# Reordering at both ends of the edge loop: the first unit's order on the tensor, scalar and vector engines, quarter-wise clearing of one accumulator table, and the first loads of the final sums

A Trainium2 kernel in raw Bass, reviewed for correctness before it was run.

## The reference

~~~python
import numpy as np
import jax
import jax.numpy as jnp
def _softmax(x, axis=-1):
    return jax.nn.softmax(x, axis=axis)
def _gelu(x):
    return jax.nn.gelu(x, approximate=True)
def _silu(x):
    return jax.nn.silu(x)
def _sigmoid(x):
    return jax.nn.sigmoid(x)
def _layernorm(x, axis=-1, eps=1e-05):
    m = jnp.mean(x, axis=axis, keepdims=True)
    v = jnp.var(x, axis=axis, keepdims=True)
    return (x - m) / jnp.sqrt(v + eps)
def _scatter_add(tgt, idx, src, axis=0):
    return tgt.at[idx].add(src)
def _segment_sum(src, seg, n):
    return jax.ops.segment_sum(src, seg, n)
kernel_name = 'mk_gnn_preln_d1_gnn_r8_4055bd'
def setup_inputs(seed: int=0):
    np.random.seed(seed)
    _w = jnp.asarray
    def _rec_inputs():
        import jax
        import jax.numpy as jnp
        _gk = jax.random.key(seed)
        x = -0.000202 + 1 * jax.random.normal(jax.random.fold_in(_gk, 1), (6250, 64), jnp.float32)
        src = jax.random.randint(jax.random.fold_in(_gk, 2), (200000,), 0, 6250, jnp.int32)
        dst = jax.random.randint(jax.random.fold_in(_gk, 3), (200000,), 0, 6250, jnp.int32)
        _o = jnp.argsort(dst, stable=True)
        src = src[_o]
        dst = dst[_o]
        edge_attr_64 = jax.random.uniform(jax.random.fold_in(_gk, 12), (200000, 64), jnp.float32, 0.0, 1)
        return (x, src, dst, edge_attr_64)
    x, src, dst, edge_attr_64 = _rec_inputs()
    def _L0_gnn_setup():
        import jax, jax.numpy as jnp
        import numpy as np
        N, E, D, K = (12500, 156250, 64, 64)
        key = jax.random.key(seed)
        ks = jax.random.split(key, 12)
        s = 1.0 / np.sqrt(D)
        return {'x': jax.random.normal(ks[0], (N, D), dtype=jnp.float32), 'i': jax.random.randint(ks[1], (E,), 0, N), 'j': jax.random.randint(ks[2], (E,), 0, N), 'rbf': jax.random.uniform(ks[3], (E, K), dtype=jnp.float32), 'Wf1': jax.random.uniform(ks[4], (D, K), jnp.float32, -s, s), 'bf1': jax.random.uniform(ks[5], (D,), jnp.float32, -s, s), 'Wf2': jax.random.uniform(ks[6], (D, D), jnp.float32, -s, s), 'bf2': jax.random.uniform(ks[7], (D,), jnp.float32, -s, s), 'Wl': jax.random.uniform(ks[8], (D, D), jnp.float32, -s, s), 'bl': jax.random.uniform(ks[9], (D,), jnp.float32, -s, s), 'gamma': jnp.ones((D,), jnp.float32), 'beta': jnp.zeros((D,), jnp.float32)}
    _L0_gnn_all = _L0_gnn_setup()
    _L0_gnn_in = {k: v for k, v in _L0_gnn_all.items() if k in ('Wf1', 'bf1', 'Wf2', 'bf2', 'Wl', 'bl', 'gamma', 'beta')}
    del _L0_gnn_all
    return {'x': x, 'src': src, 'dst': dst, 'edge_attr_64': edge_attr_64, 'L0_gnn_Wf1': _L0_gnn_in['Wf1'], 'L0_gnn_bf1': _L0_gnn_in['bf1'], 'L0_gnn_Wf2': _L0_gnn_in['Wf2'], 'L0_gnn_bf2': _L0_gnn_in['bf2'], 'L0_gnn_Wl': _L0_gnn_in['Wl'], 'L0_gnn_bl': _L0_gnn_in['bl'], 'L0_gnn_gamma': _L0_gnn_in['gamma'], 'L0_gnn_beta': _L0_gnn_in['beta']}
def reference(x, src, dst, edge_attr_64, L0_gnn_Wf1, L0_gnn_bf1, L0_gnn_Wf2, L0_gnn_bf2, L0_gnn_Wl, L0_gnn_bl, L0_gnn_gamma, L0_gnn_beta):
    import jax
    import jax.numpy as jnp
    def _L0_gnn_ref(x, i, j, rbf, Wf1, bf1, Wf2, bf2, Wl, bl, gamma, beta):
        import jax, jax.numpy as jnp
        import numpy as np
        N, E, D, K = (12500, 156250, 64, 64)
        Wxh = x @ Wl.T + bl
        h = jax.nn.silu(rbf @ Wf1.T + bf1)
        f_ij = h @ Wf2.T + bf2
        msg = f_ij * Wxh[j]
        agg = jax.ops.segment_sum(msg, i, num_segments=x.shape[0])
        y = x + agg
        mu = jnp.mean(y, axis=-1, keepdims=True)
        var = jnp.var(y, axis=-1, keepdims=True)
        return (y - mu) * jax.lax.rsqrt(var + 1e-05) * gamma + beta
    h = jnp.maximum(_layernorm(x, axis=-1), 0.0)
    x = x + _L0_gnn_ref(h, src, dst, edge_attr_64, L0_gnn_Wf1, L0_gnn_bf1, L0_gnn_Wf2, L0_gnn_bf2, L0_gnn_Wl, L0_gnn_bl, L0_gnn_gamma, L0_gnn_beta)
    return x
_drawn_inputs = setup_inputs
def setup_inputs(seed=0):
    import zlib
    import numpy as np
    out = dict(_drawn_inputs(seed))
    spreads = {'L0_gnn_gamma': (1.0, 0.2), 'L0_gnn_beta': (0.0, 0.1)}
    factors = {}
    for name, (base, spread) in spreads.items():
        noise = np.random.default_rng([zlib.crc32(name.encode()), seed]).standard_normal(out[name].shape)
        drawn = base * np.exp(spread * noise) if base else spread * noise
        out[name] = jnp.asarray(drawn.astype(out[name].dtype))
    for name, factor in factors.items():
        out[name] = (out[name] * factor).astype(out[name].dtype)
    return out
~~~

## The kernel before

This version passed the check below.

~~~python
from contextlib import ExitStack
import concourse.bass as bass
from concourse import mybir
ALU = mybir.AluOpType
ACT = mybir.ActivationFunctionType
AX_X = mybir.AxisListType.X
F32 = mybir.dt.float32
I32 = mybir.dt.int32
I16 = mybir.dt.int16
BF16 = mybir.dt.bfloat16
U32 = mybir.dt.uint32
P = 128
D = 64
NODES = 6250
EDGES = 200000
TILES = 8
UNIT = TILES * P
HALF = UNIT // 2
CHUNKS = TILES // 2
QUAD = 4
UNITS = QUAD * (-(-EDGES // (QUAD * UNIT)))
QUADS = UNITS // QUAD
BLOCKS = UNITS // 2
FEW = TILES // 2
W = -(-(NODES + P) // P)
W += W % 2
ROWS = W * P
EPS = 1e-5
BATCH = 8
C_IDENT, C_MASK, C_SPARE, C_PLACE = 0, P, 2 * P, 2 * P + 1
CONST_COLS = C_PLACE + 1
V_W1, V_W2, V_WL, V_GAMMA, V_BETA, V_BL, V_B1 = 0, P, 2 * P, 3 * P, 3 * P + D, 3 * P + 2 * D, 3 * P + 3 * D
VALUE_COLS = V_B1 + 1
THIRDS = 3
def scatters(g):
    held = [j for j in range(TILES) if g * UNIT + (j % 2) * HALF + (j // 2) * P < EDGES]
    few = g < QUAD - 1 or g >= UNITS - QUAD
    return [(j, j % FEW if few else j) for j in held]
def landings(a, g):
    return 16 * sum(to == a for before in range(g) for _, to in scatters(before))
def build(nc, x_in, attr_in, index_in, rows_in, third_in, const_in, value_in, b2_in, out):
    with ExitStack() as ctx:
        def sb(name, shape, dt=F32):
            return ctx.enter_context(nc.sbuf_tensor(name, shape, dt))
        def psum(name, cols=512):
            return ctx.enter_context(nc.psum_tensor(name, [P, cols], F32))
        def sem(name):
            return ctx.enter_context(nc.semaphore(name))
        def pair(make):
            return [make(u) for u in range(2)]
        rows_dram = nc.dram_tensor("id_rows", (UNITS, 2 * TILES * P), I16, kind="Internal").ap()
        wxh_dram = nc.dram_tensor("wxh_rows", (ROWS, D), F32, kind="Internal").ap()
        sums_dram = [nc.dram_tensor(f"sums{j}", (ROWS, D), F32, kind="Internal").ap() for j in range(TILES)]
        x = sb("x", [P, W, D])
        h = sb("h", [P, W, D])
        work = sb("work", [P, W, D])
        square = sb("square", [P, W, D])
        zeros = sb("zeros", [P, W * D])
        stat = sb("stat", [P, 4, W])
        hT = pair(lambda u: sb(f"hT{u}", [P, 512]))
        const = sb("const", [P, CONST_COLS])
        value = sb("value", [P, VALUE_COLS])
        b2 = sb("b2", [THIRDS, D])
        third = sb("third", [THIRDS, THIRDS])
        ones16 = sb("ones16", [THIRDS, P], BF16)
        b2_part = sb("b2_part", [THIRDS, D], BF16)
        b2_rest = sb("b2_rest", [THIRDS, D])
        b2_sum = sb("b2_sum", [THIRDS, D])
        b2_row = sb("b2_row", [THIRDS, D])
        b2_thirds = sb("b2_thirds", [THIRDS, D], BF16)
        ids = sb("ids", [BLOCKS, 2, 2 * TILES, P], I32)
        ids16 = sb("ids16", [BLOCKS, 2, 2 * TILES, P], I16)
        dst_first = sb("dst_first", [BLOCKS, 2])
        dst_span = sb("dst_span", [BLOCKS, 3, 2])
        dst_far = sb("dst_far", [BLOCKS, 1])
        scattered = sb("scattered", [1, 1], I32)
        window_rows = sb("window_rows", [P, 2, BLOCKS])
        eps = sb("eps", [P, 1])
        silu_first = sb("silu_first", [P, 1])
        attr = pair(lambda u: sb(f"attr{u}", [P, HALF]))
        index = pair(lambda u: sb(f"index{u}", [P, 2 * TILES], I32))
        rows = pair(lambda u: sb(f"rows{u}", [P, 2 * TILES, P], I16))
        window = pair(lambda u: sb(f"window{u}", [P, D]))
        onehot = pair(lambda u: sb(f"onehot{u}", [P, TILES, P]))
        src = pair(lambda u: sb(f"src{u}", [P, TILES]))
        hidden = pair(lambda u: sb(f"hidden{u}", [P, HALF]))
        gathered = pair(lambda u: sb(f"gathered{u}", [P, TILES, D]))
        msg = pair(lambda u: sb(f"msg{u}", [P, TILES, D]))
        last_match = pair(lambda u: sb(f"last_match{u}", [P, TILES, P]))
        matches = pair(lambda u: sb(f"matches{u}", [P, TILES]))
        spare = pair(lambda u: sb(f"spare{u}", [P, TILES]))
        target = [sb(f"target{q}", [P, TILES], U32) for q in range(QUAD)]
        summed = [sb(f"summed{q}", [P, TILES, D]) for q in range(QUAD)]
        parts = pair(lambda u: sb(f"parts{u}", [P, FEW, BATCH, D]))
        more = [square[:], zeros[:].rearrange("p (w d) -> p w d", d=D)] + [sb(f"more{k}", [P, W, D])[:] for k in range(2)]
        side = pair(lambda u: sb(f"side{u}", [P, BATCH, D]))
        ps_hidden = psum("ps_hidden")
        ps_filter = psum("ps_filter")
        ps_sum = psum("ps_sum")
        ps_gather = psum("ps_gather")
        ps_turn = pair(lambda s: psum(f"ps_turn{s}"))
        ps_first = psum("ps_first")
        ps_far = psum("ps_far")
        ident = const[:, C_IDENT:C_IDENT + P]
        mask = const[:, C_MASK:C_MASK + P]
        spare_row = const[:, C_SPARE:C_SPARE + 1]
        place = const[:, C_PLACE:C_PLACE + 1]
        w1 = value[:, V_W1:V_W1 + P]
        w2 = value[:, V_W2:V_W2 + P]
        wl = value[:, V_WL:V_WL + P]
        gamma = value[:, V_GAMMA:V_GAMMA + D]
        beta = value[:, V_BETA:V_BETA + D]
        b1 = value[:, V_B1:V_B1 + 1]
        bl = value[:, V_BL:V_BL + D]
        x_loaded = pair(lambda u: sem(f"x_loaded{u}"))
        const_loaded = sem("const_loaded")
        zeros_ready = sem("zeros_ready")
        eps_ready = sem("eps_ready")
        ln_step = sem("ln_step")
        centred = sem("centred")
        squared = sem("squared")
        variance = sem("variance")
        deviation = sem("deviation")
        h_ready = sem("h_ready")
        h_turned = sem("h_turned")
        silu_table = sem("silu_table")
        hT_ready = sem("hT_ready")
        wxh_done = sem("wxh_done")
        wxh_ready = sem("wxh_ready")
        wxh_stored = sem("wxh_stored")
        ids_loaded = sem("ids_loaded")
        ids16_ready = sem("ids16_ready")
        rows_stored = sem("rows_stored")
        pool_step = sem("pool_step")
        b2_loaded = sem("b2_loaded")
        b2_ready = sem("b2_ready")
        x_beta_done = sem("x_beta_done")
        window_rows_ready = sem("window_rows_ready")
        first_ready = sem("first_ready")
        first_spread = sem("first_spread")
        far_ready = sem("far_ready")
        far_turned = sem("far_turned")
        way_ready = sem("way_ready")
        rows_loaded = pair(lambda u: sem(f"rows_loaded{u}"))
        window_loaded = pair(lambda u: sem(f"window_loaded{u}"))
        onehot_built = pair(lambda u: sem(f"onehot_built{u}"))
        picked = pair(lambda u: sem(f"picked{u}"))
        picked_copied = pair(lambda u: sem(f"picked_copied{u}"))
        attr_loaded = pair(lambda u: sem(f"attr_loaded{u}"))
        index_loaded = pair(lambda u: sem(f"index_loaded{u}"))
        mlp1_done = pair(lambda u: sem(f"mlp1_done{u}"))
        silu_done = pair(lambda u: sem(f"silu_done{u}"))
        src_ready = pair(lambda u: sem(f"src_ready{u}"))
        match_built = pair(lambda u: sem(f"match_built{u}"))
        spare_done = sem("spare_done")
        target_ready = pair(lambda u: sem(f"target_ready{u}"))
        filter_done = pair(lambda u: sem(f"filter_done{u}"))
        gather_done = pair(lambda u: sem(f"gather_done{u}"))
        load_go = sem("load_go")
        window_go = sem("window_go")
        gather_go = sem("gather_go")
        scatter_go = sem("scatter_go")
        msg_done = sem("msg_done")
        sum_done = pair(lambda u: sem(f"sum_done{u}"))
        sum_copied = sem("sum_copied")
        earlier_landed = sem("earlier_landed")
        cleared = [sem(f"cleared{a}") for a in range(TILES)]
        settled = [sem(f"settled{a}") for a in range(TILES)]
        more_loaded = [sem(f"more_loaded{k}") for k in range(TILES - FEW)]
        more_added = sem("more_added")
        parts_loaded = pair(lambda u: sem(f"parts_loaded{u}"))
        whole_done = sem("whole_done")
        side_done = sem("side_done")
        y_done = sem("y_done")
        normal_done = sem("normal_done")
        out_ready = sem("out_ready")
        out_stored = sem("out_stored")
        def node_rows(t):
            return t.rearrange("(p w) d -> p w d", p=P)
        BATCHES = [slice(w0, min(w0 + BATCH, W)) for w0 in range(0, W, BATCH)]
        QUARTERS = [slice(w0, min(w0 + 13, W)) for w0 in range(0, W, 13)]
        HALVES = [slice(0, 26), slice(26, W)]
        def size(part):
            return (part.stop - part.start) * D
        def flat(t):
            return t.rearrange("p w d -> p (w d)")
        def run_units(eng, step):
            for t in range(QUAD):
                step(t, 0)
            with eng.Fori(0, QUADS - 2) as r:
                for t in range(QUAD, 2 * QUAD):
                    step(t, r)
            for t in range(UNITS - QUAD, UNITS):
                step(t, 0)
        def uses(t, r):
            return 2 * r + t // 2
        def later_quad(t, r):
            return t >= QUAD or not isinstance(r, int)
        def clear(eng, a, part=slice(0, W)):
            eng.dma_start(node_rows(sums_dram[a])[:, part], zeros[:].rearrange("p (w d) -> p w d", d=D)[:, part]
                          ).then_inc(cleared[a], 16)
        def choose(eng, edges):
            eng.wait_ge(way_ready, 1)
            indirect = eng.value_load(scattered[0:1, 0:1], min_val=0, max_val=1)
            with eng.If(indirect == 0):
                edges(True)
            with eng.Else():
                edges(False)
        block = ctx.enter_context(nc.Block())
        @block.sync
        def _(sp):
            for u in range(2):
                sp.dma_start(x[:, HALVES[u]], node_rows(x_in)[:, HALVES[u]]).then_inc(x_loaded[u], 16)
            sp.dma_start(ids[:], rows_in).then_inc(ids_loaded, 16)
            def load(t, r=0):
                u, g = t % 2, QUAD * r + t
                sp.dma_start(index[u][:], index_in[g]).then_inc(index_loaded[u], 16)
                sp.dma_start(attr[u][:], attr_in[g]).then_inc(attr_loaded[u], 16)
            def load_rows(t, r=0):
                u, g = t % 2, QUAD * r + t
                sp.dma_start(rows[u][:].rearrange("p j e -> p (j e)"),
                             rows_dram[bass.ds(g, 1)].to_broadcast([P, 2 * TILES * P])).then_inc(rows_loaded[u], 16)
            def buffers_free(t, r, windowed):
                u, n = t % 2, uses(t, r)
                if not windowed:
                    sp.wait_ge(gather_done[u], 16 * TILES * n)
                sp.wait_ge(src_ready[u], n)
                sp.wait_ge(match_built[u], n)
                sp.wait_ge(mlp1_done[u], n)
                sp.sem_inc(load_go, 1)
            def load_window(t, r=0):
                u, n = t % 2, uses(t, r)
                sp.wait_ge(index_loaded[u], 16 * (n + 1))
                sp.wait_ge(picked[u], n)
                sp.sem_inc(window_go, 1)
                first = sp.value_load(index[u][0:1, TILES:TILES + 1], min_val=0, max_val=NODES - 1)
                sp.dma_start(window[u][:], wxh_dram[bass.ds(first, P), :]).then_inc(window_loaded[u], 16)
            load(0)
            load(1)
            sp.wait_ge(zeros_ready, 1)
            clear(sp, 0)
            sp.wait_ge(ids16_ready, 2)
            sp.dma_start(rows_dram.rearrange("(b u) e -> b (u e)", u=2),
                         ids16[:].rearrange("b u j e -> b (u j e)")).then_inc(rows_stored, 16)
            clear(sp, 1)
            sp.wait_ge(rows_stored, 16)
            load_rows(0)
            load_rows(1)
            for n, part in enumerate(BATCHES):
                sp.wait_ge(wxh_ready, n + 1)
                sp.dma_start(node_rows(wxh_dram)[:, part], square[:, part]).then_inc(wxh_stored, 16)
            sp.wait_ge(wxh_stored, 16 * len(BATCHES))
            def edges(windowed):
                if windowed:
                    load_window(0)
                    load_window(1)
                for a in range(2, FEW):
                    clear(sp, a)
                def step(t, r):
                    buffers_free(t, r, windowed)
                    load(t, r)
                    load_rows(t, r)
                    if windowed:
                        load_window(t, r)
                for t in range(2, 2 * QUAD):
                    step(t, 0)
                    if t - 2 < TILES - FEW:
                        for n, part in enumerate(QUARTERS):
                            sp.wait_ge(scatter_go, len(QUARTERS) * (t - 2) + n + 1)
                            clear(sp, FEW + t - 2, part)
                with sp.Fori(0, QUADS - 2) as r:
                    for t in range(2 * QUAD, 3 * QUAD):
                        step(t, r)
            choose(sp, edges)
            for a in range(FEW, TILES):
                sp.wait_ge(settled[a], landings(a, UNITS))
            piece = 0
            for k, a in enumerate(range(FEW, TILES)):
                for part in QUARTERS:
                    pace = 3 * piece // 2
                    sp.wait_ge(settled[pace % FEW], landings(pace % FEW, UNITS - QUAD) + 16 * (pace // FEW + 1))
                    sp.dma_start(more[k][:, part], node_rows(sums_dram[a])[:, part]).then_inc(more_loaded[k], 16)
                    piece += 1
            for a in range(FEW):
                sp.wait_ge(settled[a], landings(a, UNITS))
            for n, part in enumerate(BATCHES):
                if n >= 2:
                    sp.wait_ge(whole_done, n - 1)
                    sp.wait_ge(side_done, n - 1)
                for a in range(FEW):
                    sp.dma_start(parts[n % 2][:, a, 0:part.stop - part.start], node_rows(sums_dram[a])[:, part]
                                 ).then_inc(parts_loaded[n % 2], 16)
        @block.gpsimd
        def _(pool):
            steps = [0]
            def then_next(ins):
                steps[0] += 1
                ins.then_inc(pool_step, 1)
                pool.wait_ge(pool_step, steps[0])
            nc.gpsimd.memset(eps[:], EPS).then_inc(eps_ready, 1)
            nc.gpsimd.memset(ones16[:], 1.0).then_inc(b2_ready, 1)
            nc.gpsimd.memset(zeros[:], 0.0).then_inc(zeros_ready, 1)
            def b2_split():
                pool.wait_ge(b2_loaded, 32)
                rest = b2[:]
                then_next(nc.gpsimd.memset(b2_sum[:], 0.0))
                for n in range(THIRDS):
                    then_next(nc.gpsimd.tensor_copy(b2_part[:], rest))
                    if n < THIRDS - 1:
                        then_next(nc.gpsimd.tensor_tensor(b2_rest[:], rest, b2_part[:], ALU.subtract))
                        rest = b2_rest[:]
                    then_next(nc.gpsimd.tensor_scalar(b2_row[:], b2_part[:], third[:, n:n + 1], None, ALU.mult))
                    then_next(nc.gpsimd.tensor_tensor(b2_sum[:], b2_sum[:], b2_row[:], ALU.add))
                nc.gpsimd.tensor_copy(b2_thirds[:], b2_sum[:]).then_inc(b2_ready, 1)
            b2_split()
            pool.wait_ge(ids_loaded, 16)
            nc.gpsimd.tensor_copy(ids16[:, 1], ids[:, 1]).then_inc(ids16_ready, 1)
            pool.wait_ge(centred, len(HALVES))
            pool.wait_ge(const_loaded, 32)
            nc.gpsimd.tensor_tensor(x[:], x[:], beta.rearrange("p (o d) -> p o d", o=1).to_broadcast([P, W, D]),
                                    ALU.add).then_inc(x_beta_done, 1)
            def gather(t, r):
                u, n = t % 2, uses(t, r)
                pool.wait_ge(index_loaded[u], 16 * (n + 1))
                pool.wait_ge(sum_done[u], n)
                pool.sem_inc(gather_go, 1)
                for j in range(TILES):
                    pool.indirect_dma_start(
                        gathered[u][:, j], None, wxh_dram,
                        bass.IndirectOffsetOnAxis(ap=index[u][:, TILES + j:TILES + j + 1].bitcast(U32), axis=0),
                    ).then_inc(gather_done[u], 16)
            def scatter(t, r):
                u, slot = t % 2, t % QUAD
                pool.wait_ge(target_ready[u], uses(t, r) + 1)
                pool.wait_ge(sum_copied, QUAD * r + t + 1)
                tiles = scatters(t)
                taken = [0] * TILES
                for k, (j, a) in enumerate(tiles):
                    if t < QUAD:
                        pool.wait_ge(cleared[a], 16 if a < FEW else 16 * len(QUARTERS))
                    pool.wait_ge(settled[a], 16 * QUAD * r + landings(a, t) + 16 * taken[a])
                    taken[a] += 1
                    pool.sem_inc(scatter_go if k < len(tiles) - 1 else earlier_landed, 1)
                    pool.indirect_dma_start(
                        sums_dram[a], bass.IndirectOffsetOnAxis(ap=target[slot][:, j:j + 1], axis=0),
                        summed[slot][:, j], None, compute_op=ALU.add).then_inc(settled[a], 16)
            pool.wait_ge(wxh_stored, 16 * len(BATCHES))
            def edges(windowed):
                def step(t, r):
                    if not windowed:
                        if t == 0:
                            gather(0, 0)
                        if t + 1 < UNITS:
                            gather(t + 1, r)
                    scatter(t, r)
                run_units(pool, step)
            choose(pool, edges)
            def finish(n):
                part = BATCHES[n]
                cols = part.stop - part.start
                pool.wait_ge(normal_done, n + 1)
                then_next(nc.gpsimd.tensor_tensor(work[:, part], work[:, part],
                                                  gamma.rearrange("p (o d) -> p o d", o=1)
                                                  .to_broadcast([P, cols, D]), ALU.mult))
                nc.gpsimd.tensor_tensor(work[:, part], work[:, part], x[:, part], ALU.add).then_inc(out_ready, 1)
            pool.wait_ge(x_beta_done, 1)
            for n, part in enumerate(BATCHES):
                cols = part.stop - part.start
                pool.wait_ge(parts_loaded[n % 2], 16 * FEW * (n // 2 + 1))
                if n >= 2:
                    pool.wait_ge(y_done, n - 1)
                nc.gpsimd.tensor_tensor(side[n % 2][:, 0:cols], parts[n % 2][:, 2, 0:cols],
                                        parts[n % 2][:, 3, 0:cols], ALU.add).then_inc(side_done, 1)
                if n >= 2:
                    finish(n - 2)
            finish(len(BATCHES) - 2)
            finish(len(BATCHES) - 1)
        def project(pe, n):
            cols = size(BATCHES[n])
            pe.wait_ge(hT_ready, n + 1)
            if n >= 2:
                pe.wait_ge(wxh_ready, n - 1)
            for k in range(cols // P):
                last = nc.tensor.matmul([ps_hidden, ps_filter][n % 2][:, k * P:(k + 1) * P],
                                        hT[n % 2][:, k * P:(k + 1) * P], wl, start=True, stop=True)
            last.then_inc(wxh_done, 1)
        def enter_unit(pe, t, r=0):
            u, b = t % 2, uses(t, r)
            pe.wait_ge(attr_loaded[u], 16 * (b + 1))
            pe.wait_ge(silu_done[1 - u], b + u)
            nc.tensor.matmul(ps_hidden[:], w1, attr[u][:], start=True, stop=True).then_inc(mlp1_done[u], 1)
        def middle_of_unit(pe, t, r, windowed):
            u, b, g = t % 2, uses(t, r), QUAD * r + t
            if windowed:
                pe.wait_ge(picked_copied[1 - u], b + u)
                pe.wait_ge(window_loaded[u], 16 * (b + 1))
                pe.wait_ge(onehot_built[u], b + 1)
                for j in range(TILES):
                    last = nc.tensor.matmul(ps_gather[:, j * D:(j + 1) * D], onehot[u][:, j], window[u][:],
                                            start=True, stop=True)
                last.then_inc(picked[u], 1)
            pe.wait_ge(msg_done, g)
            nc.tensor.matmul(ps_filter[:].rearrange("p (j d) -> p j d", d=D), ones16[:],
                             b2_thirds[:].rearrange("k (o d) -> k o d", o=1).to_broadcast([THIRDS, TILES, D]),
                             start=True, stop=False)
            pe.wait_ge(silu_done[u], b + 1)
            for k in range(CHUNKS):
                last = nc.tensor.matmul(ps_filter[:, k * P:(k + 1) * P], hidden[u][:, k * P:(k + 1) * P], w2,
                                        start=False, stop=(k == CHUNKS - 1))
            last.then_inc(filter_done[u], 1)
        def leave_unit(pe, t, r=0):
            u, b, g = t % 2, uses(t, r), QUAD * r + t
            pe.wait_ge(sum_copied, g)
            pe.wait_ge(msg_done, g + 1)
            pe.wait_ge(match_built[u], b + 1)
            for j in range(TILES):
                last = nc.tensor.matmul(ps_sum[:, j * D:(j + 1) * D], last_match[u][:, j], msg[u][:, j],
                                        start=True, stop=True)
            last.then_inc(sum_done[u], 1)
        @block.tensor
        def _(pe):
            pe.wait_ge(const_loaded, 32)
            pe.wait_ge(first_ready, 1)
            for u in range(2):
                last = nc.tensor.transpose(ps_first[:, u * BLOCKS:(u + 1) * BLOCKS],
                                           dst_first[:, u:u + 1].to_broadcast([BLOCKS, P]),
                                           ident[0:BLOCKS, 0:BLOCKS])
            last.then_inc(first_spread, 1)
            for n, part in enumerate(BATCHES):
                pe.wait_ge(h_ready, n + 1)
                if n >= 2:
                    pe.wait_ge(hT_ready, n - 1)
                for k in range(size(part) // P):
                    last = nc.tensor.transpose(ps_turn[n % 2][:, k * P:(k + 1) * P],
                                               flat(h[:, part.start + 2 * k:part.start + 2 * k + 2, :]), ident)
                last.then_inc(h_turned, 1)
                if n >= 1:
                    project(pe, n - 1)
            project(pe, len(BATCHES) - 1)
            pe.wait_ge(far_ready, 1)
            nc.tensor.transpose(ps_far[0:1, 0:BLOCKS], dst_far[:], ident[0:BLOCKS, 0:BLOCKS]).then_inc(far_turned, 1)
            pe.wait_ge(b2_ready, 2)
            pe.wait_ge(wxh_ready, len(BATCHES))
            pe.wait_ge(window_rows_ready, 1)
            pe.wait_ge(way_ready, 1)
            def edges(windowed):
                def step(t, r):
                    if t == 0:
                        enter_unit(pe, 0)
                    if t == 1:
                        leave_unit(pe, 0)
                    middle_of_unit(pe, t, r, windowed)
                    if t >= 2:
                        leave_unit(pe, t - 1, r)
                    if t + 1 < UNITS:
                        enter_unit(pe, t + 1, r)
                run_units(pe, step)
                leave_unit(pe, UNITS - 1)
            choose(pe, edges)
            for n, part in enumerate(BATCHES):
                cols = size(part)
                if n >= 2:
                    pe.wait_ge(y_done, n - 1)
                pe.wait_ge(more_added, n + 1)
                total = [ps_hidden, ps_filter][n % 2][:, 0:cols]
                nc.tensor.matmul(total, ident, flat(h[:, part]), start=True, stop=False)
                pe.wait_ge(parts_loaded[n % 2], 16 * FEW * (n // 2 + 1))
                for a in range(2):
                    last = nc.tensor.matmul(total, ident, flat(parts[n % 2][:, a, 0:cols // D]),
                                            start=False, stop=(a == 1))
                last.then_inc(whole_done, 1)
        @block.scalar
        def _(act):
            act.dma_start(b2[:], b2_in).then_inc(b2_loaded, 16)
            act.dma_start(third[:], third_in).then_inc(b2_loaded, 16)
            act.dma_start(const[:], const_in).then_inc(const_loaded, 16)
            act.dma_start(value[:], value_in).then_inc(const_loaded, 16)
            for n, half in enumerate(HALVES):
                act.wait_ge(centred, n + 1)
                nc.scalar.activation(square[:, half], work[:, half], ACT.Square).then_inc(squared, 1)
                if n == 0:
                    act.wait_ge(ids_loaded, 16)
                    nc.scalar.copy(ids16[:, 0], ids[:, 0]).then_inc(ids16_ready, 1)
            act.wait_ge(variance, 1)
            act.wait_ge(eps_ready, 1)
            nc.scalar.activation(stat[:, 3], stat[:, 2], ACT.Sqrt, bias=eps[:], scale=1.0 / D).then_inc(deviation, 1)
            for n, part in enumerate(BATCHES):
                cols = size(part)
                act.wait_ge(h_turned, n + 1)
                if n >= 2:
                    act.wait_ge(wxh_done, n - 1)
                nc.scalar.copy(hT[n % 2][:, :cols], ps_turn[n % 2][:, :cols]).then_inc(hT_ready, 1)
            nc.scalar.activation(silu_first[:], eps[:], ACT.Silu).then_inc(silu_table, 1)
            def silu(t, r=0):
                u, b = t % 2, uses(t, r)
                act.wait_ge(mlp1_done[u], b + 1)
                act.wait_ge(filter_done[u], b)
                nc.scalar.activation(hidden[u][:], ps_hidden[:], ACT.Silu, bias=b1).then_inc(silu_done[u], 1)
            def copy_picked(t, r):
                u, b = t % 2, uses(t, r)
                act.wait_ge(picked[u], b + 1)
                act.wait_ge(sum_done[u], b)
                nc.scalar.copy(gathered[u][:].rearrange("p j d -> p (j d)"), ps_gather[:]
                               ).then_inc(picked_copied[u], 1)
            def copy_sum(t, r=0):
                u, b, g = t % 2, uses(t, r), QUAD * r + t
                act.wait_ge(sum_done[u], b + 1)
                if later_quad(t, r):
                    act.wait_ge(earlier_landed, g - QUAD + 2)
                nc.scalar.copy(summed[t % QUAD][:].rearrange("p j d -> p (j d)"), ps_sum[:]).then_inc(sum_copied, 1)
            def edges(windowed):
                def step(t, r):
                    if t == 0:
                        silu(0)
                    if t == 1:
                        copy_sum(0)
                    if windowed:
                        copy_picked(t, r)
                    if t >= 2:
                        copy_sum(t - 1, r)
                    if t + 1 < UNITS:
                        silu(t + 1, r)
                run_units(act, step)
                copy_sum(UNITS - 1)
            choose(act, edges)
            def store(n):
                act.wait_ge(out_ready, n + 1)
                act.dma_start(node_rows(out)[:, BATCHES[n]], work[:, BATCHES[n]]).then_inc(out_stored, 16)
            for n, part in enumerate(BATCHES):
                act.wait_ge(centred, len(HALVES) + n + 1)
                nc.scalar.activation(square[:, part], work[:, part], ACT.Square).then_inc(squared, 1)
                act.wait_ge(variance, n + 2)
                nc.scalar.activation(stat[:, 3, part], stat[:, 2, part], ACT.Sqrt, bias=eps[:],
                                     scale=1.0 / D).then_inc(deviation, 1)
                if n >= 2:
                    store(n - 2)
            store(len(BATCHES) - 2)
            store(len(BATCHES) - 1)
            act.wait_ge(out_stored, 16 * len(BATCHES))
        @block.vector
        def _(dve):
            steps = [0]
            def then_next(ins):
                steps[0] += 1
                ins.then_inc(ln_step, 1)
                dve.wait_ge(ln_step, steps[0])
            def wide(column, n):
                return column.rearrange("p (w o) -> p w o", o=1).to_broadcast([P, n, D])
            def centre(part, y):
                then_next(nc.vector.tensor_reduce(stat[:, 0, part], y, AX_X, ALU.add))
                then_next(nc.vector.tensor_scalar(stat[:, 1, part], stat[:, 0, part], -1.0 / D, None, ALU.mult))
                return nc.vector.tensor_tensor(work[:, part], y, wide(stat[:, 1, part], part.stop - part.start),
                                               ALU.add)
            for n, half in enumerate(HALVES):
                dve.wait_ge(x_loaded[n], 16)
                centre(half, x[:, half]).then_inc(centred, 1)
            first, low, high, most = dst_first[:], dst_span[:, 0, :], dst_span[:, 1, :], dst_span[:, 2, :]
            dst = ids[:, :, TILES:2 * TILES, :].rearrange("b u j e -> b u (j e)")
            dve.wait_ge(ids_loaded, 16)
            nc.vector.tensor_copy(first, dst[:, :, 0]).then_inc(first_ready, 1)
            for n, half in enumerate(HALVES):
                dve.wait_ge(squared, n + 1)
                last = nc.vector.tensor_reduce(stat[:, 2, half], square[:, half], AX_X, ALU.add)
            last.then_inc(variance, 1)
            dve.wait_ge(deviation, 1)
            then_next(nc.vector.reciprocal(stat[:, 0], stat[:, 3]))
            for part in BATCHES:
                nc.vector.scalar_tensor_tensor(out=h[:, part], in0=work[:, part], scalar=0.0,
                                               in1=wide(stat[:, 0, part], part.stop - part.start),
                                               op0=ALU.max, op1=ALU.mult).then_inc(h_ready, 1)
            nc.vector.tensor_reduce(low, dst, AX_X, ALU.min)
            then_next(nc.vector.tensor_reduce(high, dst, AX_X, ALU.max))
            dve.wait_ge(first_ready, 1)
            then_next(nc.vector.tensor_tensor(low, first, low, ALU.subtract))
            then_next(nc.vector.scalar_tensor_tensor(out=high, in0=high, scalar=1.0 - P, in1=first,
                                                     op0=ALU.add, op1=ALU.subtract))
            then_next(nc.vector.tensor_tensor(most, low, high, ALU.max))
            nc.vector.tensor_reduce(dst_far[:], most, AX_X, ALU.max).then_inc(far_ready, 1)
            for n, part in enumerate(BATCHES):
                dve.wait_ge(wxh_done, n + 1)
                nc.vector.tensor_tensor(square[:, part], [ps_hidden, ps_filter][n % 2][:, 0:size(part)]
                                        .rearrange("p (w d) -> p w d", d=D),
                                        bl.rearrange("p (o d) -> p o d", o=1)
                                        .to_broadcast([P, part.stop - part.start, D]), ALU.add
                                        ).then_inc(wxh_ready, 1)
            dve.wait_ge(const_loaded, 32)
            dve.wait_ge(first_spread, 1)
            nc.vector.tensor_scalar(window_rows[:].rearrange("p u b -> p (u b)"), ps_first[:, 0:2 * BLOCKS],
                                    place, None, ALU.add).then_inc(window_rows_ready, 1)
            dve.wait_ge(far_turned, 1)
            then_next(nc.vector.tensor_reduce(dst_first[0:1, 0:1], ps_far[0:1, 0:BLOCKS], AX_X, ALU.max))
            nc.vector.tensor_scalar(scattered[:], dst_first[0:1, 0:1], 0.0, None, ALU.is_gt
                                    ).then_inc(way_ready, 1)
            def src_columns(t, r):
                u, b = t % 2, uses(t, r)
                dve.wait_ge(index_loaded[u], 16 * (b + 1))
                dve.wait_ge(target_ready[u], b)
                nc.vector.tensor_copy(src[u][:], index[u][:, 0:TILES]).then_inc(src_ready[u], 1)
            def onehots(t, r):
                u, b = t % 2, uses(t, r)
                dve.wait_ge(picked[u], b)
                dve.wait_ge(rows_loaded[u], 16 * (b + 1))
                nc.vector.tensor_scalar(onehot[u][:].rearrange("p j e -> p (j e)"),
                                        rows[u][:, TILES:2 * TILES, :].rearrange("p j e -> p (j e)"),
                                        window_rows[:, u, bass.ds(b, 1)], None, ALU.is_equal
                                        ).then_inc(onehot_built[u], 1)
            def last_matches(t, r):
                u, b = t % 2, uses(t, r)
                dve.wait_ge(rows_loaded[u], 16 * (b + 1))
                dve.wait_ge(src_ready[u], b + 1)
                dve.wait_ge(sum_done[u], b)
                for j in range(TILES):
                    last = nc.vector.scalar_tensor_tensor(
                        out=last_match[u][:, j], in0=rows[u][:, j, :],
                        scalar=src[u][:, j:j + 1], in1=mask, op0=ALU.is_equal, op1=ALU.mult,
                        accum_out=matches[u][:, j:j + 1])
                last.then_inc(match_built[u], 1)
            def prepare(t, r, windowed):
                src_columns(t, r)
                if windowed:
                    onehots(t, r)
                last_matches(t, r)
            def messages(t, r, windowed):
                u, b = t % 2, uses(t, r)
                dve.wait_ge(filter_done[u], b + 1)
                dve.wait_ge(sum_done[u], b)
                if windowed:
                    dve.wait_ge(picked_copied[u], b + 1)
                else:
                    dve.wait_ge(gather_done[u], 16 * TILES * (b + 1))
                nc.vector.tensor_tensor(msg[u][:].rearrange("p j d -> p (j d)"), ps_filter[:],
                                        gathered[u][:].rearrange("p j d -> p (j d)"), ALU.mult
                                        ).then_inc(msg_done, 1)
            def targets(t, r=0):
                u, b, g = t % 2, uses(t, r), QUAD * r + t
                dve.wait_ge(match_built[u], b + 1)
                nc.vector.tensor_scalar(spare[u][:], matches[u][:], 1.0, spare_row, ALU.is_gt,
                                        ALU.mult).then_inc(spare_done, 1)
                dve.wait_ge(spare_done, g + 1)
                if later_quad(t, r):
                    dve.wait_ge(earlier_landed, g - QUAD + 2)
                nc.vector.tensor_tensor(target[t % QUAD][:], spare[u][:], src[u][:], ALU.max
                                        ).then_inc(target_ready[u], 1)
            def edges(windowed):
                def step(t, r):
                    if t == 0:
                        prepare(0, 0, windowed)
                    messages(t, r, windowed)
                    if t == 0:
                        targets(0)
                    if t >= 2:
                        targets(t - 1, r)
                    if t + 1 < UNITS:
                        prepare(t + 1, r, windowed)
                run_units(dve, step)
                targets(UNITS - 1)
            choose(dve, edges)
            for k in range(TILES - FEW):
                dve.wait_ge(more_loaded[k], 16 * len(QUARTERS))
                if k < TILES - FEW - 1:
                    then_next(nc.vector.tensor_tensor(h[:], h[:], more[k], ALU.add))
                else:
                    for part in BATCHES:
                        nc.vector.tensor_tensor(h[:, part], h[:, part], more[k][:, part], ALU.add
                                                ).then_inc(more_added, 1)
            def add_up(n):
                part = BATCHES[n]
                dve.wait_ge(whole_done, n + 1)
                dve.wait_ge(side_done, n + 1)
                nc.vector.tensor_tensor(flat(h[:, part]), [ps_hidden, ps_filter][n % 2][:, 0:size(part)],
                                        flat(side[n % 2][:, 0:part.stop - part.start]), ALU.add
                                        ).then_inc(y_done, 1)
                dve.wait_ge(y_done, n + 1)
                centre(part, h[:, part]).then_inc(centred, 1)
            def spread(n):
                part = BATCHES[n]
                dve.wait_ge(squared, len(HALVES) + n + 1)
                nc.vector.tensor_reduce(stat[:, 2, part], square[:, part], AX_X, ALU.add).then_inc(variance, 1)
            def normalise(n):
                part = BATCHES[n]
                dve.wait_ge(deviation, n + 2)
                then_next(nc.vector.reciprocal(stat[:, 0, part], stat[:, 3, part]))
                nc.vector.tensor_tensor(work[:, part], work[:, part], wide(stat[:, 0, part], part.stop - part.start),
                                        ALU.mult).then_inc(normal_done, 1)
            add_up(0)
            for n in range(1, len(BATCHES)):
                spread(n - 1)
                add_up(n)
                normalise(n - 1)
            spread(len(BATCHES) - 1)
            normalise(len(BATCHES) - 1)
def kernel(**inputs):
    import numpy as np
    import concourse.bacc as bacc
    from concourse.bass_utils import run_bass_kernel_spmd
    def get(name):
        return np.asarray(inputs[name])
    f32 = np.float32
    x = np.zeros((ROWS, D), f32)
    x[:NODES] = get("x")
    attr = np.zeros((UNITS * UNIT, D), f32)
    attr[:EDGES] = get("edge_attr_64")
    attr = np.ascontiguousarray(attr.reshape(UNITS, 2, HALF, D).transpose(0, 1, 3, 2)).reshape(UNITS, P, HALF)
    def by_tile(ids, fill):
        padded = fill.astype(np.int32)
        padded[:EDGES] = ids
        return padded.reshape(UNITS, 2, CHUNKS, P).transpose(0, 3, 2, 1).reshape(UNITS, P, TILES)
    places = np.arange(UNITS * UNIT)
    index = np.ascontiguousarray(np.concatenate(
        [by_tile(get("src"), NODES + places % P), by_tile(get("dst"), np.full_like(places, NODES - 1))], axis=2))
    rows = np.ascontiguousarray(index.transpose(0, 2, 1)).reshape(BLOCKS, 2, 2 * TILES, P)
    const = np.zeros((P, CONST_COLS), f32)
    const[:, C_PLACE] = np.arange(P)
    third = np.eye(THIRDS, dtype=f32)
    const[:, C_IDENT:C_IDENT + P] = np.eye(P)
    const[:, C_MASK:C_MASK + P] = np.triu(np.ones((P, P)))
    const[:, C_SPARE] = NODES + np.arange(P)
    value = np.zeros((P, VALUE_COLS), f32)
    for at, name in ((V_W1, "L0_gnn_Wf1"), (V_W2, "L0_gnn_Wf2"), (V_WL, "L0_gnn_Wl")):
        value[:D, at:at + D] = get(name).T
        value[D:, at + D:at + P] = get(name).T
    value[:, V_GAMMA:V_GAMMA + D] = get("L0_gnn_gamma")
    value[:, V_BETA:V_BETA + D] = get("L0_gnn_beta")
    value[:D, V_B1] = get("L0_gnn_bf1")
    value[D:, V_B1] = get("L0_gnn_bf1")
    value[:, V_BL:V_BL + D] = get("L0_gnn_bl")
    b2 = np.ascontiguousarray(np.tile(get("L0_gnn_bf2"), (THIRDS, 1)))
    nc = bacc.Bacc("TRN2", target_bir_lowering=False, num_devices=1)
    arrays = {"x_in": x, "attr_in": attr, "index_in": index, "rows_in": rows,
              "third_in": third, "const_in": const, "value_in": value, "b2_in": b2}
    args = [nc.dram_tensor(name, a.shape, mybir.dt.from_np(a.dtype), kind="ExternalInput").ap()
            for name, a in arrays.items()]
    out = nc.dram_tensor("out_rows", (ROWS, D), F32, kind="ExternalOutput").ap()
    build(nc, *args, out)
    result = run_bass_kernel_spmd(nc, [arrays], core_ids=[0])
    return result.results[0]["out_rows"][:NODES]
~~~

## The change

The change shortens the start and the tail of the edge loop and leaves its steady state alone. At the start, the filter matmuls of unit 0 and the first matmul of unit 1 run before the window pick. Unit 1's index work is prepared early, and unit 0's segment sum leaves within its own step. Half of accumulator table 2 is cleared while the projected rows are still being stored. At the end, the tables that the last unit does not touch are loaded for the first two batches before the last scatters have settled.

~~~diff
--- before.py
+++ after.py
@@ -248,15 +248,18 @@
             load_rows(1)
             for n, part in enumerate(BATCHES):
                 sp.wait_ge(wxh_ready, n + 1)
                 sp.dma_start(node_rows(wxh_dram)[:, part], square[:, part]).then_inc(wxh_stored, 16)
+            for part in QUARTERS[:2]:
+                clear(sp, 2, part)
             sp.wait_ge(wxh_stored, 16 * len(BATCHES))
             def edges(windowed):
                 if windowed:
                     load_window(0)
                     load_window(1)
-                for a in range(2, FEW):
-                    clear(sp, a)
+                for part in QUARTERS[2:]:
+                    clear(sp, 2, part)
+                clear(sp, 3)
                 def step(t, r):
                     buffers_free(t, r, windowed)
                     load(t, r)
                     load_rows(t, r)
@@ -280,17 +283,23 @@
                     pace = 3 * piece // 2
                     sp.wait_ge(settled[pace % FEW], landings(pace % FEW, UNITS - QUAD) + 16 * (pace // FEW + 1))
                     sp.dma_start(more[k][:, part], node_rows(sums_dram[a])[:, part]).then_inc(more_loaded[k], 16)
                     piece += 1
-            for a in range(FEW):
-                sp.wait_ge(settled[a], landings(a, UNITS))
-            for n, part in enumerate(BATCHES):
-                if n >= 2:
-                    sp.wait_ge(whole_done, n - 1)
-                    sp.wait_ge(side_done, n - 1)
-                for a in range(FEW):
+            def load_parts(n, accumulators):
+                part = BATCHES[n]
+                for a in accumulators:
                     sp.dma_start(parts[n % 2][:, a, 0:part.stop - part.start], node_rows(sums_dram[a])[:, part]
                                  ).then_inc(parts_loaded[n % 2], 16)
+            last = {a for _, a in scatters(UNITS - 1)}
+            for ready in (set(range(FEW)) - last, last):
+                for a in sorted(ready):
+                    sp.wait_ge(settled[a], landings(a, UNITS))
+                for n in range(2):
+                    load_parts(n, sorted(ready))
+            for n in range(2, len(BATCHES)):
+                sp.wait_ge(whole_done, n - 1)
+                sp.wait_ge(side_done, n - 1)
+                load_parts(n, range(FEW))
         @block.gpsimd
         def _(pool):
             steps = [0]
             def then_next(ins):
@@ -336,9 +345,9 @@
                 tiles = scatters(t)
                 taken = [0] * TILES
                 for k, (j, a) in enumerate(tiles):
                     if t < QUAD:
-                        pool.wait_ge(cleared[a], 16 if a < FEW else 16 * len(QUARTERS))
+                        pool.wait_ge(cleared[a], 16 * (len(QUARTERS) if a in (2, *range(FEW, TILES)) else 1))
                     pool.wait_ge(settled[a], 16 * QUAD * r + landings(a, t) + 16 * taken[a])
                     taken[a] += 1
                     pool.sem_inc(scatter_go if k < len(tiles) - 1 else earlier_landed, 1)
                     pool.indirect_dma_start(
@@ -388,18 +397,19 @@
             u, b = t % 2, uses(t, r)
             pe.wait_ge(attr_loaded[u], 16 * (b + 1))
             pe.wait_ge(silu_done[1 - u], b + u)
             nc.tensor.matmul(ps_hidden[:], w1, attr[u][:], start=True, stop=True).then_inc(mlp1_done[u], 1)
-        def middle_of_unit(pe, t, r, windowed):
+        def pick(pe, t, r):
+            u, b = t % 2, uses(t, r)
+            pe.wait_ge(picked_copied[1 - u], b + u)
+            pe.wait_ge(window_loaded[u], 16 * (b + 1))
+            pe.wait_ge(onehot_built[u], b + 1)
+            for j in range(TILES):
+                last = nc.tensor.matmul(ps_gather[:, j * D:(j + 1) * D], onehot[u][:, j], window[u][:],
+                                        start=True, stop=True)
+            last.then_inc(picked[u], 1)
+        def filter_edges(pe, t, r):
             u, b, g = t % 2, uses(t, r), QUAD * r + t
-            if windowed:
-                pe.wait_ge(picked_copied[1 - u], b + u)
-                pe.wait_ge(window_loaded[u], 16 * (b + 1))
-                pe.wait_ge(onehot_built[u], b + 1)
-                for j in range(TILES):
-                    last = nc.tensor.matmul(ps_gather[:, j * D:(j + 1) * D], onehot[u][:, j], window[u][:],
-                                            start=True, stop=True)
-                last.then_inc(picked[u], 1)
             pe.wait_ge(msg_done, g)
             nc.tensor.matmul(ps_filter[:].rearrange("p (j d) -> p j d", d=D), ones16[:],
                              b2_thirds[:].rearrange("k (o d) -> k o d", o=1).to_broadcast([THIRDS, TILES, D]),
                              start=True, stop=False)
@@ -446,11 +456,17 @@
             def edges(windowed):
                 def step(t, r):
                     if t == 0:
                         enter_unit(pe, 0)
-                    if t == 1:
+                        filter_edges(pe, 0, 0)
+                        enter_unit(pe, 1)
+                        if windowed:
+                            pick(pe, 0, 0)
                         leave_unit(pe, 0)
-                    middle_of_unit(pe, t, r, windowed)
+                        return
+                    if windowed:
+                        pick(pe, t, r)
+                    filter_edges(pe, t, r)
                     if t >= 2:
                         leave_unit(pe, t - 1, r)
                     if t + 1 < UNITS:
                         enter_unit(pe, t + 1, r)
@@ -511,12 +527,14 @@
             def edges(windowed):
                 def step(t, r):
                     if t == 0:
                         silu(0)
-                    if t == 1:
-                        copy_sum(0)
+                        silu(1)
                     if windowed:
                         copy_picked(t, r)
+                    if t == 0:
+                        copy_sum(0)
+                        return
                     if t >= 2:
                         copy_sum(t - 1, r)
                     if t + 1 < UNITS:
                         silu(t + 1, r)
@@ -644,11 +662,13 @@
             def edges(windowed):
                 def step(t, r):
                     if t == 0:
                         prepare(0, 0, windowed)
+                        prepare(1, 0, windowed)
                     messages(t, r, windowed)
                     if t == 0:
                         targets(0)
+                        return
                     if t >= 2:
                         targets(t - 1, r)
                     if t + 1 < UNITS:
                         prepare(t + 1, r, windowed)
~~~

## The check

The check is the build for the chip, then a run in the instruction-level simulator with its race detector on. The run must end, and the outputs must be finite and agree with the reference within bounds. The ways it can end:

A. it passes
B. a data race: two accesses to the same memory (SBUF, PSUM or DRAM) that nothing orders, a PSUM bank conflict among them
C. a semaphore race: a wait that different increments can meet, or an increment or clear that is not ordered with a wait and can change what the wait sees
D. deadlock or hang: instructions wait on each other for ever, whether the build finds the cycle, the simulator stops, or the run times out
E. NaN or inf turns up in an output or on the way
F. wrong values: finite, but they differ from the reference by more than the check allows
G. a read of memory that was never written or still holds another tile's data, or an access out of bounds
H. the build refuses the kernel: no space, an operand or instruction that the hardware rules do not allow, or a check of the builder such as low-precision accumulation
I. the chip stops the program with an error

## The review, before the run

Constants used below: UNITS = 196, W = 50, seven BATCHES, four QUARTERS (0–13, 13–26, 26–39, 39–50), FEW = 4.

**Clearing table 2.** `QUARTERS[:2]` is issued before the `wxh_stored` wait and `QUARTERS[2:]` inside `edges`. The four slices cover 0..50 once, and only one branch runs, so `cleared[2]` ends at 64. The scatter now waits for `16 * len(QUARTERS)` when `a in (2, *range(FEW, TILES))`, that is 64 for table 2 and 16 for tables 0, 1 and 3. No partial count can satisfy the wait. `zeros` is complete, because sync passed `zeros_ready` earlier. `zeros` is later overwritten as `more[1]`. Sync issues that load only after `settled[4..7]` are full, and pool scattered to those tables only after passing every `cleared` wait of unit 0. That closes the reuse.

**Loading `parts` early.** `scatters(195)` holds offsets below 320, so j = 0, 2, 4, which map to tables 0, 2, 0. Thus `last` is {0, 2} and the first set is {1, 3}. Tables 1 and 3 receive nothing in unit 195, and each load still waits for `landings(a, UNITS)`, so no scatter can follow the read. Each of batches 0 and 1 gets 2 + 2 loads, 64 on its semaphore, which is what `16 * FEW * (n // 2 + 1)` asks for. `parts` is used nowhere earlier. Later batches keep the `whole_done` and `side_done` guards, and both follow the consumers' waits on 64.

**Tensor engine, first units.** The new order is enter 0, filter 0, enter 1, pick 0, leave 0; then pick 1, filter 1, enter 2; then pick 2, filter 2, leave 1, enter 3.
- `ps_hidden`: enter 1 waits `silu_done[0] >= 1`; enter 2 waits `silu_done[1] >= 1`.
- `ps_gather`: pick 1 waits `picked_copied[0] >= 1`; pick 2 waits `picked_copied[1] >= 1`.
- `ps_filter`: filter 1 waits `msg_done >= 1`. The start=True group is not interleaved with another group in its bank.
- `ps_sum`: leave 1 waits `sum_copied >= 1`.

Every unit is left exactly once: 0 in step 0, t-1 from step 2, 195 after the loop.

**Scalar engine.** Silu 0, silu 1, copy_picked 0, copy_sum 0; then copy_picked 1, silu 2. Silu 1 now precedes copy_picked 0, which fits because the tensor engine issues enter 1 before pick 0. With the old tensor order this could have stuck; both sides moved together. `hidden[1]` is fresh, and silu 2 waits `filter_done[0] >= 1`.

**Vector engine.** Prepare 0, prepare 1, messages 0, targets 0; then messages 1, prepare 2. Prepare 1 uses only u = 1 buffers on their first use, and needs `index_loaded[1]` and `rows_loaded[1]`, both issued before the branch. The `return` in step 0 prevents a second prepare 1.

**Cycle search.** Messages 0 needs filter 0 and copy_picked 0. Copy_picked 0 needs pick 0, which needs the window and onehot 0. Leave 0 needs messages 0, and copy_sum 0 needs leave 0. Nothing in that chain needs unit 2. Sync's refill of unit 2 needs `src_ready[0]`, `match_built[0]`, `mlp1_done[0]` and, for the window, `picked[0]` at 1, all produced in step 0. Pool's unit 0 needs `sum_copied >= 1`, `target_ready[0] >= 1` and clears of tables 0–3, all issued before sync waits on `scatter_go`. Its 7 increments per unit reach 16 within unit 2, before unit 3 needs tables 4–7.

**Direct branch.** Pool gathers 0 and 1 before scatter 0. Gather 2 waits `sum_done[0] >= 1`. Sorted `dst` keeps the run on the windowed branch in any case.

**Buffers still in flight.** `rows`, `index`, `attr` and `window` keep their guards. Early preparation only raises those counters sooner, without releasing a buffer before its reader.

**Numerics, space, shapes.** Arithmetic, scatter order, operands and allocations are unchanged. No reference to `middle_of_unit` remains.

Least trust: the step 0 reordering across three engines, where a mismatch would hang. The counts agree.

A 93%, B 2%, C 1.5%, D 2%, E 0.2%, F 0.5%, G 0.3%, H 0.4%, I 0.1%.

Forecast: A.

## The result

The version passed the check.

## Which parts matter

Each of these was run through the same check:

- the change without its part at lines 257 to 293 (from `for a in range(2, FEW):`) of the kernel before: failed with a data race ("RaceCondition: Single-core race (core 0) / WRITE(sums2) without proper synchronization with prior op WRITE(sums2) that updates cleared2 to 16, but this WRITE only waited on cleared2 >= 0. Both are SDMA packets (numbered per (queue, engine) ring, over the whole run, in the order their producers registered them): prior is packets on HWDGE queue of SP (qSPDynamicHW) engines 0,1,2,3,4,5,6,7,8,9,10,11,12,13,14,15 (#19 on engine 0); current is packets on HWDGE queue of SP (qSPDynamicHW) engines 0,1,2,3,4,5,6,7,8,9,10,11,12,13,14,15 (#23 on engine 0): same ring")
- the change without its part at lines 340 to 340 (from `pool.wait_ge(cleared[a], 16 if a < FEW else 16 * len(QUARTERS))`) of the kernel before: failed with a data race ("RaceCondition: Single-core race (core 0) / READ(sums2) without proper synchronization with prior op WRITE(sums2) that updates cleared2 to 64, but this READ only waited on cleared2 >= 32. Both are SDMA packets (numbered per (queue, engine) ring, over the whole run, in the order their producers registered them): prior is packets on HWDGE queue of SP (qSPDynamicHW) engines 0,1,2,3,4,5,6,7,8,9,10,11,12,13,14,15 (#24 on engine 0); current is packet #2 on SWDGE queue 0 (qPoolDynamic) engine 0: different DMA queues, and nothing but a waited semaphore orders pac")
- the change without its part at lines 392 to 452 (from `def middle_of_unit(pe, t, r, windowed):`) of the kernel before: passed the check

## Why

The riskiest place is accumulator table 2, which is now cleared in four pieces issued at two points of the sync program. `for part in QUARTERS[:2]:` comes before the `wxh_stored` wait, and `for part in QUARTERS[2:]:` comes inside `edges`. The slices are 0–13, 13–26, 26–39 and 39–50. No byte is written twice, and `cleared[2]` ends at 4 × 16 = 64.

That overlapping clears with no wait between them fail the check is shown by a run. With the part from `for a in range(2, FEW):` left out, the whole-table clear stayed beside the two early quarters. The run failed with a race of WRITE(sums2) against WRITE(sums2), which "only waited on cleared2 >= 0". Both writes were on the same ring, and ring position did not order them for the detector. By count, that variant would also have reached only 32 + 16 = 48 on `cleared[2]`, while pool waited for 64. The race came first, so that hang was not run.

The reader's side must move with the writer's. The scatter waits for `16 * (len(QUARTERS) if a in (2, *range(FEW, TILES)) else 1)`: 64 for table 2 and tables 4–7, and 16 for tables 0, 1 and 3. With the old wait left in, table 2 needed only 16. The run failed with READ(sums2) against the clear that "updates cleared2 to 64". The read is there because the scatter accumulates. The message says the read had waited for 32, not the 16 in the code. One reading is that the first two quarters were already ordered through `window_loaded` and `sum_copied`, since the window loads are issued after them. The evidence does not settle this. Either way, the last quarter was uncovered.

At the tail, `scatters(UNITS - 1)` covers edge offsets below 320. That keeps j = 0, 2, 4, which go to tables 0, 2, 0. The first set loaded is therefore {1, 3}. Each table still waits for `sp.wait_ge(settled[a], landings(a, UNITS))`, the count of all its scatters, before it is read.

Batches 0 and 1 each get 2 + 2 loads, so `parts_loaded` reaches the 64 that pool and the tensor engine wait for. From batch 2 on, `whole_done` and `side_done` still guard the reuse of `parts`. Loading a table of `last` in the first round without its full `settled` count could read a table still being added to. That slip was not run. The run that kept the whole-table clear also left out this tail and stopped at the clear, so it says nothing about the tail.

The new first step changes three engines. With the tensor engine's share left out (from `def middle_of_unit(pe, t, r, windowed):`), the check still passed. The old tensor order therefore works with the new scalar and vector orders.

The code shows why. The old step 0 does `enter_unit` 0, the pick and filter of unit 0, then `enter_unit` 1. None of these waits for `copy_picked` of unit 0. The scalar engine's silu 1 therefore gets its `mlp1_done[1]`, and only afterwards do `copy_picked` and `copy_sum` of unit 0 run.

In the shipped order each shared bank keeps its wait. `ps_hidden` is guarded by `silu_done`, `ps_gather` by `picked_copied`, `ps_filter` by `msg_done` and `ps_sum` by `sum_copied`. The `return` in step 0 on the tensor, scalar and vector engines keeps unit 1 from being entered, activated or prepared twice. Dropping one of those returns was not run, and neither was leaving out the scalar or vector share.

## On a chip

No chip run is shown. The scatters wait for the full completion counts of the clears, and the table loads for those of the scatters. The Trainium skill's page "DMA: Bandwidth & Descriptors" says only the full count means the data has landed. Whether the new order saves time, and how the direct-gather branch behaves if a run selects it, rest on nothing shown.

## The review in hindsight

The forecast was right. The deciding step was the count on table 2: four disjoint slices, `cleared[2]` at 64, a wait of 64, and "No partial count can satisfy the wait." The two failing runs show that both halves of that argument are needed.

One claim was wrong: "With the old tensor order this could have stuck; both sides moved together." The run with the old tensor order passed. It was assumed that silu 1 ahead of `copy_picked` 0 needs the new tensor order. In the old step 0 the tensor engine reaches `enter_unit(pe, t + 1, r)` after waiting, on the scalar side, only for `silu_done[0]` at 1 and for `silu_done[1]` and `picked_copied[1]` at 0. Nothing that silu 1 waits for depends on `copy_picked` 0.

As far as the runs go, the three-engine reorder, where the review put the least trust, was the more forgiving place: the one mismatch tried there passed, and others were not run. The clear and its wait were the pair that broke when either half was left out.

## What to carry to other kernels

When one DMA write is split into pieces, check three things together: the pieces are disjoint and cover the whole, every old whole-size write is gone, and each reader waits, itself or through an earlier wait that it follows, for every piece it reads (on one shared semaphore, as here, for the new total). Here leaving out the writer's half gave a data race between two writes on the same ring, and leaving out the reader's half gave one between a clear and a scatter's read. When work is reordered across engines, trace each wait to its producer before calling a mixed order a deadlock. Here one mixed order passed.
